# A change to a kernel

A Trainium2 kernel in raw Bass. Each change is traced through the code before it is run; then its result is given, and at the end why.

## The inputs

The reference program's inputs, by name, type and shape:

~~~text
x: float32 [16, 128, 512]
ctx_2048: float32 [16, 128, 512]
L0_xattn_w: float32 [512]
L0_xattn_u: float32 [512]
L0_ffn_gate_w: float32 [512, 16]
L0_ffn_gate_b: float32 [16]
L0_ffn_ew1: float32 [16, 512, 128]
L0_ffn_eb1: float32 [16, 128]
L0_ffn_ew2: float32 [16, 128, 512]
L0_ffn_eb2: float32 [16, 512]
L0_ffn_sw1: float32 [2, 512, 2048]
L0_ffn_sb1: float32 [2, 2048]
L0_ffn_sw2: float32 [2, 2048, 512]
L0_ffn_sb2: float32 [2, 512]
~~~

## The kernel

This version passes the check below. Parts that the changes do not touch are left out, as marked.

~~~python
import concourse.bass as bass
from concourse import mybir
from contextlib import ExitStack
class Steps:
    def __init__(self, sem, names):
        self.sem, self.names = sem, names.split()
    def at(self, round_, name=None):
        n = len(self.names) if name is None else self.names.index(name) + 1
        return round_ * len(self.names) + n
def mixed_layer(nc, x, ctx_in, decay, bonus, gate_w, gate_b, ew1, eb1, ew2, eb2, sw1, sb1, sw2, sb2, out):
    f32, f32r, bf16 = mybir.dt.float32, mybir.dt.float32r, mybir.dt.bfloat16
    i32, u32 = mybir.dt.int32, mybir.dt.uint32
    ALU, ACT, AX = mybir.AluOpType, mybir.ActivationFunctionType, mybir.AxisListType
    P = 128
    B, T, D = x.shape
    E, _, HR = ew1.shape
    S_EXP, _, HS = sw1.shape
    GB = 4
    NQ = B // GB
    TT = 32
    TB = T // TT
    NT = NQ * TB
    QT = GB * T
    NTOK = B * T
    KC = D // P
    CB = D // 32
# ... lines 27 to 29 left out
    NCH = NQ * CH
# ... lines 31 to 37 left out
    RING = 3
# ... lines 39 to 41 left out
    TPE = NTOK // P
# ... lines 43 to 45 left out
    TH = T // 2
    TS = TH + 1
# ... lines 48 to 59 left out
    keep_dram = nc.dram_tensor("rows_kept", (2, P, TB * D), f32, kind="Internal").ap()
# ... lines 61 to 64 left out
    with top:
        def sb(name, shape, dt=f32, where=top):
            return where.enter_context(nc.sbuf_tensor(name, shape, dt))
        def sem(name):
            return top.enter_context(nc.semaphore(name))
# ... lines 70 to 72 left out
        X2 = sb("X2", [P, NQ, TB, D], where=token_mem)
# ... lines 74 to 122 left out
        ident = sb("ident", [P, P])
        tri = sb("tri", [P, P], bf16)
# ... lines 125 to 129 left out
        thr = sb("thr", [P, TPE])
# ... lines 131 to 139 left out
        cap_uw = sb("cap_uw", [P, CW])
        cap = sb("cap", [P, 1])
        shift = sb("shift", [P, 1])
# ... lines 143 to 156 stand in the diff
        rstd = sb("rstd", [P, TB])
        logits = sb("logits", [P, TB, E])
        gates = sb("gates", [P, TB, E])
# ... lines 160 to 162 left out
        gt = sb("gt", [P, E])
        top8 = sb("top8", [P, 8])
        idx8 = sb("idx8", [P, 8], u32)
        idxf = sb("idxf", [P, 2])
        oh = sb("oh", [P, 2, E])
        member = sb("member", [P, E], bf16)
        msum = sb("msum", [P, E], bf16)
# ... lines 170 to 176 left out
        c_all = sb("c_all", [P, NT, 2])
        cnt = sb("cnt", [P, E])
        nt = sb("nt", [P, E])
# ... lines 180 to 190 left out
        bias_s = sb("bias_s", [P, D])
# ... lines 192 to 199 left out
        es = sb("es", [P, CB, TS], where=wkv_mem)
        ev = sb("ev", [P, CB, TS], where=wkv_mem)
        qq = sb("qq", [P, CB, TS], where=wkv_mem)
        pp = sb("pp", [P, CB, TS], where=wkv_mem)
        den = sb("den", [P, CB, TH], where=wkv_mem)
        num = sb("num", [P, CB, TH], where=wkv_mem)
        yy = sb("yy", [P, CB, TH], where=wkv_mem)
        ramp = sb("ramp", [P, T], where=wkv_mem)
# ... lines 208 to 230 left out
        acc = [top.enter_context(nc.psum_tensor(f"acc{i}", [P, D], f32)) for i in range(TB)]
        up = [top.enter_context(nc.psum_tensor(f"up{i}", [P, QT], f32)) for i in range(RING)]
        misc = top.enter_context(nc.psum_tensor("misc", [P, 512], f32))
# ... lines 234 to 262 left out
        x_tile = [sem(f"x_tile{i}") for i in range(TB)]
# ... lines 264 to 275 left out
        w1_hi, w2_hi, h_hi, h_full = sem("w1_hi"), sem("w2_hi"), sem("h_hi"), sem("h_full")
        w1_lo, w2_lo, h_lo = sem("w1_lo"), sem("w2_lo"), sem("h_lo")
        up_done, down_done = sem("up_done"), sem("down_done")
# ... lines 279 to 285 stand in the diff
        b1_ok = sem("b1_ok")
        ln1 = Steps(sem("ln1"), "s0 s1 s2 s3 a0 a1 a2 a3 veps n0 n1 n2 n3")
        early1 = Steps(sem("early1"), "s a veps")
        kn_ok = sem("kn_ok")
        early2 = Steps(sem("early2"), "s a veps")
        tab = Steps(sem("tab"), "wu neg pos down uw cap")
        boost_arg = sem("boost_arg")
        tabs0 = Steps(sem("tabs0"), "keep grow boost")
# ... lines 294 to 308 stand in the diff
        rT, rup, ry = sem("rT"), sem("rup"), sem("ry")
        r2hi, r2lo = sem("r2hi"), sem("r2lo")
        r1, rxc, rhh, rff, rhl, rye = sem("r1"), sem("rxc"), sem("rhh"), sem("rff"), sem("rhl"), sem("rye")
# ... lines 312 to 314 left out
        def need(eng, s, value):
            if not isinstance(value, int) or value > 0:
                eng.wait_ge(s, value)
# ... lines 318 to 396 left out
        def _(sp):
# ... lines 398 to 419 left out
            def load_tiles(tiles):
                rows = slice(tiles[0], tiles[-1] + 1)
                for g in range(GB):
                    sp.dma_start(X2[32 * g:32 * g + 32, 0, rows], xq[0, g, :, rows]).then_inc(x_tile[tiles[0]], 16)
            def load_values(tiles):
                rows = slice(tiles[0], tiles[-1] + 1)
                for g in range(GB):
                    sp.dma_start(vin[32 * g:32 * g + 32, rows], vq[0, g, :, rows]).then_inc(v_tile[tiles[0]], 16)
# ... lines 428 to 442 left out
            for e, row in ((0, bias_s[:]), (1, bias_g[:, 0])):
                sp.dma_start(row, sb2[e:e + 1].broadcast_to([P, D])).then_inc(s_in, 16)
# ... lines 445 to 456 left out
            for q in range(1, NQ):
                last = q == NQ - 1
                c0 = CH * q
                chunks = HOLD - c0 if last else CH
# ... lines 461 to 469 stand in the diff
                    sp.wait_ge(up_done, c0)
                    sp.wait_ge(gate_ps, NQ - 1)
                    sp.wait_ge(keep_out, 32)
                    for e in range(EH):
                        sp.dma_start(e2raw[:, e], ew2[e]).then_inc(e2_in[0], 16)
                rounds = 1 + E // 4 if last else (chunks - 3) // 3
# ... lines 476 to 480 left out
                if last:
# ... lines 482 to 484 left out
                            sp.dma_start(ew1_sb[:, e], ew1_c[e]).then_inc(ew_in, 16)
                        for e in range(EH + 2 * i - 2, EH + 2 * i):
                            sp.dma_start(e2raw[:, e], ew2[e]).then_inc(e2_in[i], 16)
# ... lines 488 to 493 stand in the diff
                    load_w2(c0 + n, c0 + n, n)
                    load_w1(c0 + n + 3, c0 + n + 3, (n + 3) % CH)
# ... lines 496 to 500 left out
            for c in range(HOLD, NCH):
# ... lines 502 to 505 left out
                if c in (HOLD + 4, HOLD + 6):
                    sp.wait_ge(ry, SLOT_TILES)
                    q = (c - HOLD - 4) // 2
                    sp.dma_start(X2[:, q].rearrange("p t d -> p (t d)"), keep_dram[q]).then_inc(keep_in[q], 16)
            for at, q in enumerate(TAIL_QUADS):
# ... lines 511 to 513 left out
                for g in range(GB):
                    sp.dma_start(outq[q, g], X2[32 * g:32 * g + 32, q]).then_inc(out_done, 16)
            for t in range(TB):
                sp.wait_ge(acc_free, TB * (NQ - 1) + len(y_bank) + t + 1)
                for g in (0, 1):
                    sp.dma_start(outq[NQ - 1, g, :, t], X2[32 * g:32 * g + 32, NQ - 1, t]).then_inc(out_done, 16)
            sp.wait_ge(out_done, 16 * GB * (NQ - 1 + TB))
        @block.tensor
        def _(pe):
# ... lines 523 to 526 left out
            def up_product(c, static, q):
# ... lines 528 to 532 left out
                tok = tokens(c)
                for k in range(KC):
                    last = splits(up[slot][:, tok], (w1hi[:, slot, k], w1lo[:, slot, k]),
# ... lines 536 to 540 left out
            def routed_T(s):
# ... lines 542 to 544 left out
                for k in range(KC):
                    last = nc.tensor.transpose(t_bank[i][:, P * k:P * k + P], gathered(s)[:, P * k:P * k + P],
# ... lines 547 to 554 left out
            class step:
                engine = pe
                def __new__(cls, c, static=None):
# ... lines 558 to 572 left out
                    for t in tiles:
                        hh = hhi[:, slot, P * t:P * t + P]
                        if first and q and n == 0:
                            pe.wait_ge(acc_free, TB * (q - 1) + t + 1)
# ... lines 577 to 582 left out
                    for t in tiles:
                        last = nc.tensor.matmul(acc[t][:], hlo[:, slot, P * t:P * t + P], w2hi[:, slot],
# ... lines 585 to 587 left out
                    last.then_inc(down_done, 1)
# ... lines 589 to 591 left out
            def transpose_x(t, rows, bank):
                pe.wait_ge(norm, t + 1)
                for k in range(KC):
                    last = nc.tensor.transpose(bank[:, P * k:P * k + P], rows[:, P * k:P * k + P], ident[:])
                last.then_inc(xT_ps, 1)
            def gate_product(q):
                pe.wait_ge(con.sem, con.at(0, "glo"))
                block_ready(q)
                for k in range(KC):
                    nc.tensor.matmul(misc[:], gw2[:, k], xhi[:, (q + 1) % 2, k], start=k == 0, stop=False)
                    last = nc.tensor.matmul(misc[:], gw2[:, k], xlo[:, (q + 1) % 2, k], start=False, stop=k == KC - 1)
                last.then_inc(gate_ps, 1)
# ... lines 604 to 611 stand in the diff
                nc.tensor.matmul(misc[:, RANK0:RANK0 + E], tri[:], member[:], start=True, stop=False)
                nc.tensor.matmul(misc[:, RANK0:RANK0 + E], ones_bf[:], msum[:], start=False, stop=True)\
                    .then_inc(rank_ps, 1)
            pe.wait_ge(pcon.sem, pcon.at(0, "id"))
            def key_T(i):
                pe.wait_ge(kn_ok, i + 1)
                if i == 2:
                    pe.wait_ge(x2_ok, 1)
                if i == 3:
                    pe.wait_ge(v_ok, TB)
                for k in range(KC):
                    last = nc.tensor.transpose(key_bank[i][:, P * k:P * k + P], kn[:, i, P * k:P * k + P], ident[:])
                last.then_inc(kT_ps, 1)
            def value_T(i):
                pe.wait_ge(v_tile[min(i, 2)], 16 * GB)
                for k in range(KC):
                    last = nc.tensor.transpose(value_bank[i][:, P * k:P * k + P], vin[:, i, P * k:P * k + P], ident[:])
                last.then_inc(vT_ps, 1)
            def result_T(i):
                pe.wait_ge(wkv0.sem, wkv0.at(i, "y"))
                if i in (1, 2):
                    pe.wait_ge(ek_ok, i + 2)
                if i == 3:
                    pe.wait_ge(x2_ok, i)
                rows = flat(den[:])[:, D * (i % 2):D * (i % 2) + D]
                for k in range(KC):
                    last = nc.tensor.transpose(result_bank[i][:, P * k:P * k + P], rows[:, P * k:P * k + P], ident[:])
                last.then_inc(yT_ps, 1)
# ... lines 640 to 647 left out
            pe.wait_ge(uw_in, 16 * 4)
            nc.tensor.transpose(misc[:, 0:2 * CW], wu[:].rearrange("b g c -> b (g c)"),
                                ident[0:2 * CW, 0:2 * CW]).then_inc(uw_ps, 1)
# ... lines 651 to 663 stand in the diff
                pe.wait_ge(pw1_in[p], 16)
                pe.wait_ge(xf_ok, i + 1)
                need(pe, pre_h, n - 2)
                for k in range(KC):
                    last = nc.tensor.matmul(up[n % RING][:, 0:P], early_w1(p)[:, P * k:P * k + P], xf[:, k, P * i:P * i + P],
                                            start=k == 0, stop=k == KC - 1)
                last.then_inc(pre_up, 1)
# ... lines 671 to 673 left out
                pe.wait_ge(pre_h, n + 1)
                nc.tensor.matmul(acc[i][:], hf[:, n % RING, piece(n)], early_w2(p), start=p == 0, stop=False)\
                    .then_inc(pre_down, 1)
# ... lines 677 to 682 stand in the diff
                    key_T(3)
                if n in RESULT_AT:
                    result_T(RESULT_AT[n])
# ... lines 686 to 694 left out
            for q in range(NQ):
# ... lines 696 to 698 left out
                def tile(tb, j, q=q):
                    t = TB * q + tb
                    if j == 0 and q < NQ - 1:
                        pe.wait_ge(gsm.sem, gsm.at(q, "lg"))
                        if not isinstance(t, int) or t:
                            pe.wait_ge(rt.sem, rt.at(t - 1, "rank"))
                        transpose_x(t + TB, xt, misc)
                    if j == 1:
                        if q < NQ - 1:
                            pe.wait_ge(xhi_ok, t + TB + 1)
                            pe.wait_ge(xlo_ok, t + TB + 1)
                        else:
                            pe.wait_ge(gsm.sem, gsm.at(q, "lg"))
                            pe.wait_ge(rt.sem, rt.at(t - 1, "msum"))
                        routing_products(t)
                def late(j):
                    if j == 0:
                        pe.wait_ge(rt.sem, rt.at(NT - 1, "msum"))
# ... lines 717 to 729 left out
                    pe.wait_ge(rt.sem, rt.at(TB * (q + 1) - 1, "rank"))
                    gate_product(q + 1)
            def routed_up(s):
# ... lines 733 to 735 left out
                for k in range(KC):
                    last = nc.tensor.matmul(r_bank[s % 2][:, 0:P], e1[:, s % 3, k], xgT[:, s % 2, k],
# ... lines 738 to 771 left out
            for t in range(TB):
                for c in (NCH - 2, NCH - 1):
                    slot, tok = c % RING, slice(P * t, P * t + P)
                    nc.tensor.matmul(acc[t][:], hhi[:, slot, tok], w2hi[:, slot], start=False, stop=False)
                    nc.tensor.matmul(acc[t][:], hhi[:, slot, tok], w2lo[:, slot], start=False, stop=False)
                    last = nc.tensor.matmul(acc[t][:], hlo[:, slot, tok], w2hi[:, slot], start=False,
# ... lines 778 to 780 left out
        def _(act):
# ... lines 782 to 790 left out
            class step:
                engine = act
                def __new__(cls, c, static=None):
# ... lines 794 to 796 left out
                    bias, tok = b1_col[:, bass.ds(cc, 1)], tokens(c)
                    last = isinstance(c, int) and c == NCH - 1
# ... lines 799 to 817 left out
                act.wait_ge(wkv.sem, wkv.at(r - 2, "den"))
# ... lines 819 to 834 left out
                act.wait_ge(wkv0.sem, wkv0.at(i, "den"))
# ... lines 836 to 843 left out
            def first_grow():
                act.wait_ge(tab.sem, tab.at(0, "down"))
                act.wait_ge(pcon.sem, pcon.at(0, "ramp"))
                for b in range(KC):
                    last = nc.scalar.activation(grow0[:, b], ramp[:], ACT.Exp, scale=w_down[:, CB + b:CB + b + 1])
# ... lines 849 to 857 left out
            def table_relu(b):
                if b == 0:
                    act.wait_ge(tab.sem, tab.at(0))
                    act.wait_ge(con.sem, con.at(0, "cap"))
                ins = nc.scalar.activation(boost[:, b, 1:], ramp[:, 1:], ACT.Relu, bias=cap_uw[:, b:b + 1],
                                           scale=w_pos[:, b:b + 1])
                if b == CB - 1:
                    ins.then_inc(tabs.sem, 1)
# ... lines 866 to 872 left out
                act.wait_ge(gsm.sem, gsm.at(q, "sub"))
# ... lines 874 to 883 left out
            for at, vector in ((0, decay), (CW, bonus)):
                act.dma_start(wu[at + CB:at + CW], vector.rearrange("(b g p) -> b g p", g=GB, p=32)).then_inc(uw_in, 16)
                act.dma_start(wu[at:at + CB], vector.rearrange("(b o p) -> b o p", o=1, p=32)
                              .broadcast_to([CB, GB, 32])).then_inc(uw_in, 16)
# ... lines 888 to 894 left out
            def x_hi_again(i):
                act.wait_ge(xf_ok, i + 1)
                tok = slice(P * i, P * i + P)
                nc.scalar.copy(xhi[:, 1, :, tok], xf[:, :, tok]).then_inc(xhi_ok, 1)
            def pre_gelu(n):
                p = n % PRE
                act.wait_ge(b1_ok, 1)
                act.wait_ge(pre_up, n + 1)
                need(act, pre_down, n - 5)
                nc.scalar.activation(hf[:, n % RING, piece(n)], up[n % RING][:, 0:P], ACT.Gelu,
                                     bias=b1_col[:, p:p + 1]).then_inc(pre_h, 1)
# ... lines 906 to 911 left out
            for b in range(CB // 2 - 1):
# ... lines 913 to 915 left out
            for b in range(CB // 2 - 1, CB):
                table_grow(b)
            for i in range(HT, TB):
# ... lines 919 to 933 stand in the diff
            nc.scalar.preload_act_table_set("natural_log_exp_and_others")
            early_reciprocal(2)
            early_exp(3)
# ... lines 937 to 951 stand in the diff
            x_hi(3, 1, 3, x_bank[3])
            nc.scalar.preload_act_table_set("natural_log_exp_and_others")
            table_boost()
# ... lines 955 to 1009 left out
        def _(dve):
# ... lines 1011 to 1018 left out
            class step:
                engine = dve
                def __new__(cls, c, static=None):
                    static = c if static is None else static
                    slot = static % RING
                    last = isinstance(c, int) and c == NCH - 1
# ... lines 1025 to 1030 left out
                    tok = tokens(c)
# ... lines 1032 to 1043 left out
            def const(ins):
                ins.then_inc(con.sem, 1)
            def after(steps, r, name):
                dve.wait_ge(steps.sem, steps.at(r, name))
            def ln1_stats(q):
                dve.wait_ge(x_in[q], 16 * GB)
                dve.wait_ge(norm, TB * q)
                for tb in range(TB):
                    V.bn_stats(st6[:, tb], X2[:, q, tb]).then_inc(ln1.sem, 1)
                for tb in range(TB):
                    after(ln1, q - 1, f"s{tb}")
                    V.bn_aggr(mv[:, tb], st6[:, tb]).then_inc(ln1.sem, 1)
                after(ln1, q - 1, "a3")
                V.tensor_scalar(veps[:], mv[:, :, 1], EPS, None, ALU.add).then_inc(ln1.sem, 1)
            def ln1_apply(q):
                dve.wait_ge(rstd1, TB + q)
                dve.wait_ge(xn_out, 16 * TB * q)
                dve.wait_ge(xT_ps, TB * q)
                for tb in range(TB):
                    V.tensor_scalar(kn[:, tb], X2[:, q, tb], mv[:, tb, 0:1], rstd[:, tb:tb + 1],
# ... lines 1064 to 1069 stand in the diff
                V.tensor_scalar(veps[:, i:i + 1], mv[:, i, 1:2], EPS, None, ALU.add).then_inc(steps.sem, 1)
            def early_ln1(i):
                dve.wait_ge(x_tile[min(i, 2)], 16 * GB)
                early_stats(early1, i)
            def early_ln1_apply(i):
                dve.wait_ge(rstd1, i + 1)
                V.tensor_scalar(kn[:, i], X2[:, 0, i], mv[:, i, 0:1], rstd[:, i:i + 1],
                                ALU.subtract, ALU.mult).then_inc(kn_ok, 1)
# ... lines 1078 to 1081 left out
            def early_ln2_apply(i):
                dve.wait_ge(rstd2, i + 1)
                dve.wait_ge(kT_ps, i + 1)
                V.tensor_scalar(xn[:, i], X2[:, 0, i], mv[:, i, 0:1], rstd[:, i:i + 1],
                                ALU.subtract, ALU.mult).then_inc(norm, 1)
            def x_lo_again(i):
                dve.wait_ge(xhi_ok, i + 1)
                tok = slice(P * i, P * i + P)
                V.tensor_tensor(xlo[:, 1, :, tok], xf[:, :, tok], f(xhi[:, 1, :, tok]), ALU.subtract)\
                    .then_inc(xlo_ok, 1)
            def edo(ins):
                ins.then_inc(wkv0.sem, 1)
# ... lines 1094 to 1104 left out
            def early_h(i):
                after(tabs0, 0, "boost")
                if i > 1:
                    after(wkv0, i - 2, "y")
                    dve.wait_ge(yT_ps, i - 1)
                edo(V.tensor_tensor(by_group(part(den, i)), by_group(part(ek, i)), early_times(boost0, i), ALU.mult))
            def early_hv(i):
                dve.wait_ge(v_ok, i + 1)
                after(wkv0, i, "h")
                if i > 1:
# ... lines 1115 to 1121 stand in the diff
                    after(wkv0, i - 1, "num")
                    edo(V.tensor_copy(state(es)[:, :, 0:1], state(qq)[:, :, TT:]))
                else:
# ... lines 1125 to 1131 stand in the diff
                edo(V.tensor_tensor(state(ev)[:, :, 1:], state(es)[:, :, 1:], values(i), ALU.mult))
            def early_num(i):
                if i:
                    edo(V.tensor_copy(state(ev)[:, :, 0:1], state(pp)[:, :, TT:]))
                else:
                    edo(V.memset(state(ev)[:, :, 0:1], 0.0))
                after(wkv0, i, "cp")
                edo(V.tensor_tensor_scan(flat(state(pp)), flat(keep1[:]), flat(state(ev)), 0.0, ALU.mult, ALU.add))
# ... lines 1140 to 1150 left out
            def early_add(i):
                dve.wait_ge(yT_ps, i + 1)
                V.tensor_tensor(X2[:, 0, i], X2[:, 0, i], result_bank[i][:], ALU.add).then_inc(x2_ok, 1)
# ... lines 1154 to 1156 left out
            def wkv_key_rows(q, s):
                r, rows = 2 * q + s - 2, bass.ds(TB // 2 * s, TB // 2)
# ... lines 1159 to 1163 left out
                V.transpose(ek[:].rearrange("p c (tb t) -> p c tb t", t=TT),
                            kn[:, rows, :].rearrange("p tb (c k) -> p c tb k", k=32)).then_inc(wt.sem, 1)
            def wkv_value_rows(q, s):
                r, rows = 2 * q + s - 2, bass.ds(TB // 2 * s, TB // 2)
                dve.wait_ge(v_in, 16 * GB * q)
# ... lines 1169 to 1226 left out
            def wkv_back(q, s):
                r, rows = 2 * q + s - 2, bass.ds(TB // 2 * s, TB // 2)
# ... lines 1229 to 1246 left out
            def ln2_quad(q):
                dve.wait_ge(x2_ok, TB + 2 * q)
                after(ln1, q - 1, "n3")
                for tb in range(TB):
                    V.bn_stats(st6[:, tb], X2[:, q, tb]).then_inc(ln2.sem, 1)
                for tb in range(TB):
                    after(ln2, q - 1, f"s{tb}")
                    V.bn_aggr(mv[:, tb], st6[:, tb]).then_inc(ln2.sem, 1)
                after(ln2, q - 1, "a3")
                V.tensor_scalar(veps[:], mv[:, :, 1], EPS, None, ALU.add).then_inc(ln2.sem, 1)
            def ln2_apply(q, tb, t, rows):
                dve.wait_ge(rstd2, TB + q)
                dve.wait_ge(xn_out, 16 * t)
                dve.wait_ge(xT_ps, t)
                V.tensor_scalar(rows, X2[:, q, tb], mv[:, tb, 0:1],
                                rstd[:, bass.ds(tb, 1)], ALU.subtract, ALU.mult).then_inc(norm, 1)
            def x_lo(tb, par, t, bank):
                dve.wait_ge(xhi_ok, t + 1)
                tok = bass.ds(P * tb, P)
                V.tensor_tensor(xlo[:, par, :, tok], bank[:].rearrange("p (k n) -> p k n", k=KC),
                                f(xhi[:, par, :, tok]), ALU.subtract).then_inc(xlo_ok, 1)
            def spread(col):
                return col.unsqueeze(2).broadcast_to([P, TB, E])
            def gate_parts(q):
                dve.wait_ge(gate_ps, q + 1)
                after(con, 0, None)
# ... lines 1273 to 1280 stand in the diff
                V.tensor_tensor(gates[:], logits[:], spread(gmax[:]), ALU.subtract).then_inc(gsm.sem, 1)
            def gates_norm(q):
                dve.wait_ge(gexp, q + 1)
                V.tensor_reduce(gsum[:], gates[:], AX.X, ALU.add).then_inc(gsm.sem, 1)
                after(gsm, q, "sum")
                V.reciprocal(grec[:], gsum[:]).then_inc(gsm.sem, 1)
                after(gsm, q, "rec")
                V.tensor_tensor(gates[:], gates[:], spread(grec[:]), ALU.mult).then_inc(gsm.sem, 1)
            def rdo(ins):
                ins.then_inc(rt.sem, 1)
            def route_pick(q, tb, t):
# ... lines 1292 to 1295 left out
                after(rt, t, "gt")
                apart(dve)
                rdo(V.max(top8[:], gt[:]))
                after(rt, t, "max")
                apart(dve)
                rdo(V.max_index(idx8[:], top8[:], gt[:]))
                after(rt, t, "idx")
                rdo(V.tensor_copy(idxf[:], idx8[:, 0:2]))
# ... lines 1304 to 1310 stand in the diff
                rdo(V.tensor_tensor(member[:], oh[:, 0], oh[:, 1], ALU.add))
            def route_place(t):
                dve.wait_ge(rank_ps, t + 1)
                rdo(V.tensor_tensor(rb[:], misc[:, RANK0:RANK0 + E], ebase[:], ALU.add))
                after(rt, t, "rank")
                for j in range(2):
                    rdo(V.tensor_tensor(rsel[:, j], oh[:, j], rb[:], ALU.mult))
                after(rt, t, "m2")
                rdo(V.tensor_reduce(posf[:], rsel[:], AX.X, ALU.add))
                after(rt, t, "pos")
                need(dve, scat, 32 * t)
# ... lines 1322 to 1344 stand in the diff
            const(V.memset(keep1[:, :, 0:1], 0.0))
            const(V.memset(boost0[:, :, 0:1], 0.0))
            const(V.memset(boost[:, :, 0:1], CAP))
            const(V.memset(cap[:], CAP))
            const(V.memset(shift[:], -SHIFT))
            const(V.memset(carry[:], 0.0))
            after(con, 0, "c0")
            const(V.memset(carry[:, 1:2], 1.0))
# ... lines 1353 to 1359 left out
            def gate_weights():
                dve.wait_ge(pcon.sem, pcon.at(0))
                dve.wait_ge(c_in, 16 * 4)
                after(con, 0, "gz")
                const(V.tensor_copy(gw2[:, :, 0:E], gw_f[:]))
                after(con, 0, "ghi")
                const(V.tensor_tensor(gw2[:, :, 32:32 + E], gw_f[:], f(gw2[:, :, 0:E]), ALU.subtract))
            def shared_bias():
                dve.wait_ge(s_in, 16 * S_EXP)
                const(V.tensor_tensor(bias_s[:], bias_s[:], bias_g[:, 0], ALU.add))
            early_ln1(0)
            tables()
# ... lines 1372 to 1390 stand in the diff
            early_ln1(3)
            early_ev(1)
            early_num(1)
            early_ln1_apply(3)
            early_result(1)
# ... lines 1396 to 1404 stand in the diff
            early_result(2)
# ... lines 1406 to 1414 stand in the diff
            early_result(3)
            x_lo(2, 1, 2, x_bank[2])
            early_add(3)
            early_ln2(3)
            x_lo_again(0)
            early_ln2_apply(3)
# ... lines 1421 to 1427 left out
            for q in range(NQ):
# ... lines 1429 to 1446 left out
                def tile(tb, j, q=q):
# ... lines 1448 to 1451 left out
                        route_pick(q, tb, t)
                    if j == 1:
                        if q < NQ - 1:
# ... lines 1455 to 1469 stand in the diff
                    dve.wait_ge(cnt_ps, 1)
                    dve.wait_ge(cz, 2)
                    cdo(V.tensor_copy(cnt[:], misc[:, 0:E]))
                    after(cph, 0, "cnt")
                    cdo(V.tensor_tensor(cmp[:], cnt[:].unsqueeze(2).broadcast_to([P, E, TPE]),
                                        thr[:].unsqueeze(1).broadcast_to([P, E, TPE]), ALU.is_gt))
                    after(cph, 0, "cmp")
                    cdo(V.tensor_reduce(nt[:], cmp[:], AX.X, ALU.add))
# ... lines 1478 to 1508 left out
                def final(j):
                    if j == 0:
                        dve.wait_ge(rv_ps, 1)
                        V.tensor_copy(rvT[:], misc[0:1, 0:P]).then_inc(tvec.sem, 1)
                        V.tensor_copy(ohT[32:32 + E], misc[32:32 + E, 0:P]).then_inc(tvec.sem, 1)
                        dve.wait_ge(tab_in, 16)
                        V.tensor_copy(ids_f[0:SLOT_TILES], ids_i[0:SLOT_TILES]).then_inc(tvec.sem, 1)
                    if j == 1:
                        dve.wait_ge(ids_ps, 1)
                        dve.wait_ge(bs_ps, 1)
                        V.tensor_copy(xrow[:], misc[:, P:P + NS]).then_inc(tvec.sem, 1)
                        V.tensor_copy(bslot[:], misc[:, 2 * P:2 * P + NS]).then_inc(tvec.sem, 1)
# ... lines 1521 to 1529 left out
            def routed_x(s):
                dve.wait_ge(rT, s + 1)
                need(dve, rup, s - 1)
                V.tensor_copy(xgT[:, s % 2], t_bank[s % 2][:].rearrange("p (k n) -> p k n", k=KC)).then_inc(rxc, 1)
            def routed_h(s):
                i = s % RB
                dve.wait_ge(rhh, s + 1)
                dve.wait_ge(rff, s + 1)
                need(dve, ry, s - 1)
                V.tensor_tensor(rlo[:, s % 2], rf[:, i], f(rhi[:, i]), ALU.subtract).then_inc(rhl, 1)
# ... lines 1540 to 1545 stand in the diff
            routed_h(0)
            for s in range(SLOT_TILES):
                if s + 3 < SLOT_TILES:
# ... lines 1549 to 1573 left out
            for t in range(TB):
                dve.wait_ge(tile_ready, t + 1)
                V.tensor_tensor(X2[:, NQ - 1, t], X2[:, NQ - 1, t], acc[t][:], ALU.add).then_inc(acc_free, 1)
        @block.gpsimd
        def _(pool):
            G = nc.gpsimd
            def const(ins):
                ins.then_inc(pcon.sem, 1)
# ... lines 1582 to 1598 stand in the diff
            const(G.iota(iota_p[:], [[0, 1]], base=0, channel_multiplier=1, allow_small_or_imprecise_dtypes=True))
            const(G.iota(tokid[:], [[P, NT]], base=0, channel_multiplier=1))
            const(G.memset(tok_stage[:], 0))
            const(G.memset(zero_i[:], 0))
            pool.wait_ge(pcon.sem, pcon.at(0))
# ... lines 1604 to 1608 left out
            def rstd_quad(q):
                pool.wait_ge(ln1.sem, ln1.at(q - 1, "veps"))
                G.tensor_tensor(rstd[:], veps[:], neg_half[:], ALU.pow).then_inc(rstd1, 1)
            def rstd_quad2(q):
                pool.wait_ge(ln2.sem, ln2.at(q - 1, "veps"))
                G.tensor_tensor(rstd[:], veps[:], neg_half[:], ALU.pow).then_inc(rstd2, 1)
            def store_rows(t, rows):
                pool.wait_ge(norm, t + 1)
                pool.dma_start(xn_tiles[t], rows).then_inc(xn_out, 16)
            def scatter(t):
                need(pool, scat, 32 * t)
                G.tensor_copy(tok_stage[:], tokid[:, bass.ds(t, 1)]).then_inc(pst, 1)
                pool.wait_ge(pst, t + 1)
                pool.wait_ge(rt.sem, rt.at(t, "pint"))
                apart(pool)
                pool.indirect_dma_start(out=table_dram[:, :], out_offset=bass.IndirectOffsetOnAxis(
                    ap=pos_stage[:, 0:1], axis=0), in_=tok_stage[:], in_offset=None).then_inc(scat, 16)
                pool.indirect_dma_start(out=table_dram[:, :], out_offset=bass.IndirectOffsetOnAxis(
                    ap=pos_stage[:, 1:2], axis=0), in_=tok_stage[:], in_offset=None).then_inc(scat, 16)
            def gather_bias(t):
# ... lines 1629 to 1638 stand in the diff
                pool.wait_ge(steps.sem, steps.at(i, "veps"))
                G.tensor_tensor(rstd[:, i:i + 1], veps[:, i:i + 1], neg_half[:, i:i + 1], ALU.pow).then_inc(done, 1)
            def boost_args():
                pool.wait_ge(pcon.sem, pcon.at(0, "ramp"))
                pool.wait_ge(tab.sem, tab.at(0, "uw"))
                pool.wait_ge(con.sem, con.at(0, "boost0"))
                for b in range(KC):
                    last = G.tensor_scalar(boost0[:, b, 1:], ramp[:, 1:], w_down[:, CB + b:CB + b + 1],
                                           uw[:, CB + b:CB + b + 1], ALU.mult, ALU.add)
                last.then_inc(boost_arg, 1)
                pool.wait_ge(boost_arg, 1)
                G.tensor_scalar(boost0[:, :, 1:], boost0[:, :, 1:], CAP, None, ALU.min).then_inc(boost_arg, 1)
# ... lines 1651 to 1658 stand in the diff
                if i + 1 < TB:
                    rstd_tile(early2, i + 1, rstd2)
            pool.wait_ge(tz, 16)
            for q in range(NQ):
                def head(j, q=q):
# ... lines 1664 to 1666 left out
                    elif j == 0:
                        pool.wait_ge(xT_ps, NT)
                        pool.wait_ge(xn_out, 16 * NT)
                        G.memset(rv[:], 0.0).then_inc(cz, 1)
                        G.memset(ids_f[:], 0.0).then_inc(cz, 1)
                def mid(q=q):
                    rstd_quad2(q + 1)
# ... lines 1674 to 1680 stand in the diff
                def late(j):
                    if j == 2:
                        pool.wait_ge(cph.sem, cph.at(0))
                        pool.wait_ge(scat, 32 * NT)
                        pool.indirect_dma_start(out=ids_i[0:SLOT_TILES, :], out_offset=None, in_=table_rows[:, :],
                                                in_offset=bass.IndirectOffsetOnAxis(
                                                    ap=trow_i[0:SLOT_TILES, 0:1], axis=0)).then_inc(tab_in, 16)
                schedule(q, step, head, lambda s, j: None, mid, tile, late)
            pool.wait_ge(tvec.sem, tvec.at(0))
            def gather(s):
                need(pool, rT, s - XGB + 1)
                pool.indirect_dma_start(out=gathered(s), out_offset=None, in_=xn_dram[:, :],
                                        in_offset=bass.IndirectOffsetOnAxis(ap=xrow[:, s:s + 1], axis=0))\
                    .then_inc(g_in[s % XGB], 16)
            def take_w1(s):
                e = pool.value_load(rvT[0:1, s:s + 1], min_val=0, max_val=E - 1)
                need(pool, rup, s - 2)
                G.tensor_copy(e1[:, s % 3], ew1_sb[:, e]).then_inc(r1, 1)
# ... lines 1699 to 1716 left out
            def gather_rows(k):
# ... lines 1718 to 1720 left out
                for tb in range(TB):
                    pool.indirect_dma_start(out=yg[:, q, j, tb], out_offset=None, in_=y_dram[:, :],
                                            in_offset=bass.IndirectOffsetOnAxis(
# ... lines 1724 to 1746 left out
~~~

## The check

Each version is built for the chip and then run in the instruction-level simulator with its race detector on. The run must end, and the outputs must be finite and agree with the reference within bounds. A version can fail by a data race, a semaphore race, a deadlock, NaN or inf, wrong values, a read of memory that it has not written, or a refusal by the build. The simulator fills memory that was never written with NaN and refuses most reads of bytes that still belong to an earlier tile.

## Change 1, to the kernel above

~~~diff
--- before.py
+++ after.py
@@ -143,14 +143,14 @@
         carry = sb("carry", [P, 2])
         gw_f = sb("gw_f", [P, KC, E])
         gw2 = sb("gw2", [P, KC, P], f32r)
-        sel = sb("sel", [64, E])
         gb_b = sb("gb_b", [P, E])
         b1_rows = sb("b1_rows", [CH, P])
         b1_col = sb("b1_col", [P, CH])
         eb1_at = sb("eb1_at", [64, P])
         lgT = sb("lgT", [64, D])
         bias_g = sb("bias_g", [P, 2, D])
-        bias_at = sb("bias_at", [P, 2], i32)
+        bias_at = sb("bias_at", [P, NT, 2], i32)
+        bias_stage = sb("bias_stage", [P, 2], i32)
         st6 = sb("st6", [P, TB, 6])
         mv = sb("mv", [P, TB, 2])
         veps = sb("veps", [P, TB])
@@ -279,7 +279,7 @@
         acc_free, tile_ready = sem("acc_free"), sem("tile_ready")
         keep_out, keep_in = sem("keep_out"), [sem("keep_in0"), sem("keep_in1")]
         rstd1, rstd2 = sem("rstd1"), sem("rstd2")
-        gexp, xhi_ok, bias_in, s_in = sem("gexp"), sem("xhi_ok"), sem("bias_in"), sem("s_in")
+        gexp, xhi_ok, bias_in, bias_ok, s_in, bst = sem("gexp"), sem("xhi_ok"), sem("bias_in"), sem("bias_ok"), sem("s_in"), sem("bst")
         uw_ps = sem("uw_ps")
         xT_ps, gate_ps, lg_ps, rank_ps = sem("xT_ps"), sem("gate_ps"), sem("lg_ps"), sem("rank_ps")
         b1_ps, cnt_ps, rv_ps, ids_ps, bs_ps = sem("b1_ps"), sem("cnt_ps"), sem("rv_ps"), sem("ids_ps"), sem("bs_ps")
@@ -294,15 +294,15 @@
         rec0 = Steps(sem("rec0"), "ln rec")
         tabs = Steps(sem("tabs"), "grow relu boost keep")
         wt = Steps(sem("wt"), "tk tv")
-        wkv0 = Steps(sem("wkv0"), "es h hv cq sq den ev cp sp num nt nr y")
+        wkv0 = Steps(sem("wkv0"), "es cq sq h hv den ev cp sp num nt nr y")
         wkv = Steps(sem("wkv"), "es h ev hv cq sq den cp sp num nt nr y ty")
         wexp = Steps(sem("wexp"), "e ln rec")
         ln2 = Steps(sem("ln2"), "s0 s1 s2 s3 a0 a1 a2 a3 veps")
         norm, xlo_ok, x2_ok = sem("norm"), sem("xlo_ok"), sem("x2_ok")
-        gsm = Steps(sem("gsm"), "parts lg max sub sum rec gates")
-        rt = Steps(sem("rt"), "gt max idx idxf c e bi o1 o2 mem rank m1 m2 pos pint pall msum bias0 bias1 bias2")
+        gsm = Steps(sem("gsm"), "parts high lg max sub sum rec gates")
+        rt = Steps(sem("rt"), "gt max idx idxf c e bi o1 o2 mem rank m1 m2 pos pint pall msum")
         con = Steps(sem("con"), "keep0 keep1 first0 boost0 cap shift c0 c1 half ms ones o16 gz qz pz ghi glo shb")
-        pcon = Steps(sem("pcon"), "ramp id0 tri0 sel0 id tri sela selb ie eb thr ip tok stage z")
+        pcon = Steps(sem("pcon"), "ramp id0 tri0 id tri ie eb thr ip tok stage z")
         cph = Steps(sem("cph"), "cnt cmp nt tend fin etile move es ctiles ts trow0 rve eq trow oh tri mul shift row")
         tvec = Steps(sem("tvec"), "rvT ohT idf xrow bs")
         pst, cz = sem("pst"), sem("cz")
@@ -461,9 +461,6 @@
                 for n in range(3):
                     load_w2(c0 + n, c0 + n, n)
                     load_w1(c0 + n + 3, c0 + n + 3, n + 3)
-                if q in (1, 2):
-                    sp.wait_ge(acc_free, TB * q)
-                    sp.dma_start(keep_dram[q - 1], X2[:, q - 1].rearrange("p t d -> p (t d)")).then_inc(keep_out, 16)
                 if last:
                     sp.wait_ge(xT_ps, NT)
                     sp.wait_ge(xn_out, 16 * NT)
@@ -488,6 +485,10 @@
                 else:
                     with sp.Fori(1, rounds) as i:
                         three(i)
+                if q in (1, 2):
+                    sp.wait_ge(acc_free, TB * q)
+                    sp.wait_ge(bias_ok, 3 * TB * q)
+                    sp.dma_start(keep_dram[q - 1], X2[:, q - 1].rearrange("p t d -> p (t d)")).then_inc(keep_out, 16)
                 if q + 2 < NQ:
                     load_quad(q + 2)
                 for n in range(3 * rounds, chunks):
@@ -604,8 +605,8 @@
             def gate_transpose(q):
                 pe.wait_ge(gsm.sem, gsm.at(q, "parts"))
                 for tb in range(TB):
-                    last = nc.tensor.matmul(misc[:, E * tb:E * tb + E], lgT[:, P * tb:P * tb + P], sel[:],
-                                            start=True, stop=True)
+                    last = nc.tensor.transpose(misc[:, 64 * tb:64 * tb + 64], lgT[:, P * tb:P * tb + P],
+                                               ident[0:64, 0:64])
                 last.then_inc(lg_ps, 1)
             def routing_products(t):
                 pe.wait_ge(rt.sem, rt.at(t, "mem"))
@@ -651,13 +652,12 @@
             key_T(0)
             for i in range(TB):
                 value_T(i)
+            result_T(0)
             key_T(1)
-            result_T(0)
             pe.wait_ge(pcon.sem, pcon.at(0, "tri"))
             pe.wait_ge(c_in, 16 * 4)
             pe.wait_ge(tab.sem, tab.at(0, "wu"))
             nc.tensor.transpose(misc[:, 0:CH], b1_rows[:], ident[0:CH, 0:CH]).then_inc(b1_ps, 1)
-            key_T(2)
             early_x(0)
             def pre_up_product(n):
                 i, p = divmod(n, PRE)
@@ -677,6 +677,7 @@
             pe.wait_ge(ek_ok, HT)
             pe.wait_ge(v_ok, HT + 1)
             pre_up_product(0)
+            key_T(2)
             pre_up_product(1)
             for n in range(N0):
                 if n == 2:
@@ -919,15 +920,18 @@
                 early_values(i)
             act.wait_ge(b1_ps, 1)
             nc.scalar.copy(b1_col[:], misc[:, 0:CH]).then_inc(b1_ok, 1)
-            for b in range(CB - 4):
+            for b in range(4):
                 table_relu(b)
             x_full(0)
+            for b in range(4, 7):
+                table_relu(b)
             early_exp(2)
-            for b in range(CB - 4, CB):
-                table_relu(b)
             early_reciprocal(1)
-            for n in range(6):
+            for n in range(3):
                 pre_gelu(n)
+            for n in range(3, 6):
+                pre_gelu(n)
+                table_relu(n + 4)
             x_full(1)
             pre_gelu(6)
             pre_gelu(7)
@@ -937,15 +941,20 @@
             pre_gelu(8)
             x_hi_again(0)
             pre_gelu(9)
+            table_relu(10)
             x_hi_again(1)
             pre_gelu(10)
+            table_relu(11)
             for n in range(11, 13):
                 pre_gelu(n)
+                table_relu(n + 1)
             nc.scalar.preload_act_table_set("natural_log_exp_and_others")
             early_reciprocal(3)
             x_hi(2, 1, 2, x_bank[2])
             pre_gelu(13)
+            table_relu(14)
             pre_gelu(14)
+            table_relu(15)
             for n in range(15, N0):
                 pre_gelu(n)
                 split_w1(n - 15, n - 15)
@@ -1064,6 +1073,8 @@
                                     ALU.subtract, ALU.mult).then_inc(ln1.sem, 1)
             def early_stats(steps, i):
                 V.bn_stats(st6[:, i], X2[:, 0, i]).then_inc(steps.sem, 1)
+                early_moments(steps, i)
+            def early_moments(steps, i):
                 after(steps, i, "s")
                 V.bn_aggr(mv[:, i], st6[:, i]).then_inc(steps.sem, 1)
                 after(steps, i, "a")
@@ -1115,7 +1126,7 @@
                     after(wkv0, i - 2, "y")
                 edo(V.scalar_tensor_tensor(out=part(num, i), in0=part(den, i), scalar=TOP, in1=values(i),
                                            op0=ALU.min, op1=ALU.mult))
-            def early_den(i):
+            def early_scan(i):
                 after(tabs0, 0, "keep")
                 after(con, 0, "keep1")
                 if i:
@@ -1125,7 +1136,8 @@
                     edo(V.memset(state(es)[:, :, 0:1], 0.0))
                 after(wkv0, i, "cq")
                 edo(V.tensor_tensor_scan(flat(state(qq)), flat(keep1[:]), flat(state(es)), 0.0, ALU.mult, ALU.add))
-                after(wkv0, i, "sq")
+            def early_den(i):
+                after(wkv0, i, "hv")
                 edo(V.scalar_tensor_tensor(out=part(den, i), in0=part(den, i), scalar=TOP,
                                            in1=state(qq)[:, :, 0:TT], op0=ALU.min, op1=ALU.add))
             def early_ev(i):
@@ -1273,8 +1285,11 @@
                 V.tensor_copy(lgT[:], misc[0:64]).then_inc(gsm.sem, 1)
             def gates_max(q):
                 dve.wait_ge(lg_ps, q + 1)
-                V.tensor_tensor(logits[:], misc[:, 0:TB * E].rearrange("p (t e) -> p t e", e=E),
+                both = misc[:, 0:64 * TB].rearrange("p (t e) -> p t e", e=64)
+                V.tensor_tensor(logits[:], both[:, :, 0:E],
                                 gb_b[:].unsqueeze(1).broadcast_to([P, TB, E]), ALU.add).then_inc(gsm.sem, 1)
+                after(gsm, q, "high")
+                V.tensor_tensor(logits[:], logits[:], both[:, :, 32:32 + E], ALU.add).then_inc(gsm.sem, 1)
                 after(gsm, q, "lg")
                 V.tensor_reduce(gmax[:], logits[:], AX.X, ALU.max).then_inc(gsm.sem, 1)
                 after(gsm, q, "max")
@@ -1304,7 +1319,7 @@
                 rdo(V.tensor_copy(c_all[:, t] if isinstance(t, int) else c_all[:, t, :], top8[:, 0:2]))
                 after(rt, t, "idxf")
                 rdo(V.tensor_copy(e_all[:, t] if isinstance(t, int) else e_all[:, t, :], idxf[:]))
-                rdo(V.tensor_copy(bias_at[:], idxf[:]))
+                rdo(V.tensor_copy(bias_at[:, t] if isinstance(t, int) else bias_at[:, t, :], idxf[:]))
                 for j in range(2):
                     rdo(V.tensor_scalar(oh[:, j], iota_e[:], idxf[:, j:j + 1], None, ALU.is_equal))
                 after(rt, t, "o2")
@@ -1322,23 +1337,25 @@
                 rdo(V.tensor_copy(pos_stage[:], posf[:]))
                 rdo(V.tensor_copy(pos_all[:, t] if isinstance(t, int) else pos_all[:, t, :], posf[:]))
                 rdo(V.tensor_tensor(msum[:], msum[:], member[:], ALU.add))
-            def route_bias(q, tb, t):
-                rows = X2[:, q, tb]
+            def route_bias(q, t):
+                rows = X2[:].rearrange("p q t d -> p (q t) d")[:, t]
+                gate = c_all[:].rearrange("p n j -> p (n j)")
                 dve.wait_ge(bias_in, 32 * (t + 1))
+                need(dve, acc_free, TB * q)
                 for j in range(2):
                     if j:
-                        after(rt, t, "bias0")
-                    rdo(V.scalar_tensor_tensor(out=rows, in0=bias_g[:, j], scalar=top8[:, j:j + 1], in1=rows,
-                                               op0=ALU.mult, op1=ALU.add))
+                        dve.wait_ge(bias_ok, 3 * t + 1)
+                    V.scalar_tensor_tensor(out=rows, in0=bias_g[:, j], scalar=gate[:, bass.ds(2 * t + j, 1)], in1=rows,
+                                           op0=ALU.mult, op1=ALU.add).then_inc(bias_ok, 1)
                 after(con, 0, "shb")
-                after(rt, t, "bias1")
-                rdo(V.tensor_tensor(rows, rows, bias_s[:], ALU.add))
+                dve.wait_ge(bias_ok, 3 * t + 2)
+                V.tensor_tensor(rows, rows, bias_s[:], ALU.add).then_inc(bias_ok, 1)
             def split_e2(e):
                 dve.wait_ge(r2hi, e2_order.index(e) + 1)
                 V.tensor_tensor(e2lo[:, e], e2raw[:, e], f(e2hi[:, e]), ALU.subtract).then_inc(r2lo, 1)
             def take_block(q):
                 dve.wait_ge(down_done, CH * (q + 1))
-                after(rt, TB * (q + 1) - 1, "bias2")
+                dve.wait_ge(bias_ok, 3 * (TB * (q + 1) - 1))
                 for t in range(TB):
                     V.tensor_tensor(X2[:, q, t], X2[:, q, t], acc[t][:], ALU.add).then_inc(acc_free, 1)
             const(V.memset(keep[:, :, 0:1], 0.0))
@@ -1372,19 +1389,23 @@
             early_ln1_apply(0)
             early_ln1(1)
             early_es(0)
+            early_scan(0)
             early_h(0)
             early_hv(0)
             early_den(0)
-            early_ln1_apply(1)
             early_ev(0)
             early_num(0)
             early_result(0)
-            early_ln1(2)
+            early_ln1_apply(1)
+            dve.wait_ge(x_tile[2], 16 * GB)
+            V.bn_stats(st6[:, 2], X2[:, 0, 2]).then_inc(early1.sem, 1)
             early_add(0)
             early_ln2(0)
+            early_moments(early1, 2)
+            early_ln2_apply(0)
             early_ln1_apply(2)
-            early_ln2_apply(0)
             early_es(1)
+            early_scan(1)
             early_h(1)
             early_hv(1)
             early_den(1)
@@ -1396,9 +1417,10 @@
             early_es(2)
             early_add(1)
             early_ln2(1)
+            early_scan(2)
+            early_ln2_apply(1)
             early_h(2)
             early_hv(2)
-            early_ln2_apply(1)
             early_den(2)
             early_ev(2)
             early_num(2)
@@ -1406,9 +1428,10 @@
             early_es(3)
             early_add(2)
             early_ln2(2)
+            early_scan(3)
+            early_ln2_apply(2)
             early_h(3)
             early_hv(3)
-            early_ln2_apply(2)
             early_den(3)
             early_ev(3)
             early_num(3)
@@ -1455,15 +1478,18 @@
                             if q:
                                 dve.wait_ge(up_done, CH * q)
                             x_lo(tb, q % 2, t + TB, misc)
+                        if not isinstance(t, int) or t:
+                            route_bias(q, t - 1)
                     if j == 2:
                         route_place(t)
-                        route_bias(q, tb, t)
                     if isinstance(tb, int) and tb == TB - 1 and q + 2 < NQ:
                         if j == 2:
                             ln1_stats(q + 2)
                 def late(j):
                     if j == 1:
                         slots()
+                    if j == 2:
+                        route_bias(NQ - 1, NT - 1)
                 def cdo(ins):
                     ins.then_inc(cph.sem, 1)
                 def slots():
@@ -1540,6 +1566,7 @@
             routed_x(0)
             routed_x(1)
             dve.wait_ge(down_done, HOLD)
+            dve.wait_ge(bias_ok, 3 * NT)
             for t in range(len(y_bank)):
                 V.tensor_tensor(X2[:, NQ - 1, t], X2[:, NQ - 1, t], y_bank[t][:], ALU.add).then_inc(acc_free, 1)
             routed_x(2)
@@ -1582,17 +1609,11 @@
             const(G.iota(ramp[:], [[1, T]], base=0, channel_multiplier=0, allow_small_or_imprecise_dtypes=True))
             const(G.memset(ident[:], 0.0))
             const(G.memset(tri[:], 1.0))
-            const(G.memset(sel[:], 0.0))
-            pool.wait_ge(pcon.sem, pcon.at(0, "sel0"))
+            pool.wait_ge(pcon.sem, pcon.at(0, "tri0"))
             const(G.affine_select(out=ident[:], in_=ident[:], compare_op=ALU.not_equal, fill=1.0, base=0,
                                   pattern=[[-1, P]], channel_multiplier=1))
             const(G.affine_select(out=tri[:], in_=tri[:], compare_op=ALU.is_gt, fill=0.0, base=0,
                                   pattern=[[1, P]], channel_multiplier=-1))
-            const(G.affine_select(out=sel[:], in_=sel[:], compare_op=ALU.not_equal, fill=1.0, base=0,
-                                  pattern=[[-1, E]], channel_multiplier=1))
-            pool.wait_ge(pcon.sem, pcon.at(0, "sela"))
-            const(G.affine_select(out=sel[:], in_=sel[:], compare_op=ALU.not_equal, fill=1.0, base=-32,
-                                  pattern=[[-1, E]], channel_multiplier=1))
             const(G.iota(iota_e[:], [[1, E]], base=0, channel_multiplier=0, allow_small_or_imprecise_dtypes=True))
             const(G.iota(ebase[:], [[NTOK, E]], base=0, channel_multiplier=0, allow_small_or_imprecise_dtypes=True))
             const(G.iota(thr[:], [[P, TPE]], base=0, channel_multiplier=0, allow_small_or_imprecise_dtypes=True))
@@ -1629,10 +1650,15 @@
                 pool.wait_ge(rt.sem, rt.at(t, "bi"))
                 if isinstance(t, int) and t == 0:
                     pool.wait_ge(con.sem, con.at(0, "shb"))
+                else:
+                    pool.wait_ge(bias_ok, 3 * t)
+                at = bias_at[:].rearrange("p n j -> p (n j)")
+                G.tensor_copy(bias_stage[:], at[:, bass.ds(2 * t, 2)]).then_inc(bst, 1)
+                pool.wait_ge(bst, t + 1)
                 apart(pool)
                 for j in range(2):
                     pool.indirect_dma_start(out=bias_g[:, j], out_offset=None, in_=eb2[:, :],
-                                            in_offset=bass.IndirectOffsetOnAxis(ap=bias_at[:, j:j + 1], axis=0))\
+                                            in_offset=bass.IndirectOffsetOnAxis(ap=bias_stage[:, j:j + 1], axis=0))\
                         .then_inc(bias_in, 16)
             pool.wait_ge(con.sem, con.at(0, "half"))
             def rstd_tile(steps, i, done):
@@ -1651,8 +1677,8 @@
             rstd_tile(early1, 0, rstd1)
             boost_args()
             rstd_tile(early1, 1, rstd1)
+            rstd_tile(early2, 0, rstd2)
             rstd_tile(early1, 2, rstd1)
-            rstd_tile(early2, 0, rstd2)
             rstd_tile(early1, 3, rstd1)
             for i in range(TB):
                 store_rows(i, xn[:, i])
@@ -1674,7 +1700,7 @@
                 def tile(tb, j, q=q):
                     if j == 0 and q < NQ - 1:
                         store_rows(TB * (q + 1) + tb, xt)
-                    if j == 0:
+                    if j == 1:
                         gather_bias(TB * q + tb)
                     if j == 2:
                         scatter(TB * q + tb)
~~~

### Trace

1. Hunks in order.
- Buffers: `sel` goes, `bias_at` becomes `[P, NT, 2]`, `bias_stage` is new.
- Semaphores: `bias_ok` and `bst` are new.
- Steps: `wkv0` is reordered; `gsm` gains "high"; `rt` loses bias0..2; `pcon` loses four names.
- SP: the `keep_dram` store moves behind the `three` rounds and gains a `bias_ok` wait.
- PE: `gate_transpose` uses transposes into `misc[:, 0:64*TB]`; `result_T(0)` goes before `key_T(1)`; `key_T(2)` goes after `pre_up_product(0)`.
- ACT: the `table_relu` calls are spread out.
- DVE: `early_moments` and `early_scan` are split out; `gates_max` uses two adds; `route_bias` runs one tile late; `take_block` has a new wait; the early order changes; there is a late(2) call and a `bias_ok` wait before `y_bank`.
- Pool: `sel` building goes; `gather_bias` is staged and moved to j == 1; `rstd_tile(early2, 0)` comes earlier.

2. Counted names. `pcon` increments are ramp, ident, tri, two selects, iota_e, ebase, thr, iota_p, tokid, tok_stage and zero_i: 12, against 12 names. `rt`: `route_pick` gives gt, max, idx, idxf, c, e, bi, o1, o2, mem (10) and `route_place` gives rank, m1, m2, pos, pint, pall, msum (7): 17 names. `gsm`: parts, high, lg, max, sub, sum, rec, gates: 8 and 8.

3. Gate logits. The new transpose takes `lgT[:, P*tb:P*tb+P]`, [64, 128], with a 64x64 identity and gives [128, 64], all f32. Four outputs fill columns 0..255 of one bank. Could they destroy live columns? `gate_product` has just written all of `misc`, and "parts" guards the read of it. Row 32+e lands in column 64tb+32+e, so the second add supplies the low weight part that `sel` used to sum. Each add has one PSUM input, as the Trainium skill's PSUM page requires for VectorE. The second waits for "high" before reading `logits`. PE reuses `misc` only after "lg", the later of the two reads. Closed.

4. `early_scan`. DVE issues es, cq, sq, h, hv, den, ev and so on for each of rounds 0 to 3, matching the new names. Round 2 is `early_es(2)`, `early_scan(2)`, `early_h(2)`, `early_hv(2)`, `early_den(2)`. Does den read `qq` unfenced? `after(wkv0, i, "hv")` counts past "sq". Carry-in reads old `qq` after `after(wkv0, i - 1, "num")`. Round 0 waits for the tabs0 "keep" count, which precedes "boost". Closed.

5. Early statistics. `early1` has 6 counts after tiles 0 and 1; the loose `bn_stats` makes 7, and `early_moments(early1, 2)` waits for 2*3+1 = 7, then makes 8 and 9. The tile is guarded by `x_tile[2]`. Pool now waits early1(1), early2(0), early1(2). DVE makes early2(0) before moments 2, then `early_ln2_apply(0)` needs rstd2 = 1 and kT_ps 1. No cycle. Later, rstd2(1) follows `store_rows(0)`, needing norm 1, already given; rstd2(2) follows `store_rows(1)`, needing norm 2 from `early_ln2_apply(1)`, which precedes `early_ln2(2)`.

6. PE reorder. `result_T(0)` waits y(0); DVE now applies ln1 for tile 1 only after `early_result(0)`. A cycle would exist if ACT ran `early_exp(1)` before `early_reciprocal(0)`. Those two calls lie in ACT lines left out, so nothing printed shows that order. Printed PE and DVE orders agree with each other: y(0), then kn_ok 2, then `key_T(1)`.

7. Banks in that reorder. Is `key_bank[1]` the bank of `result_bank[0]`? In the passing order `result_T(0)` followed `key_T(1)` with only y(0) as guard, and y(0) needed no exp of tile 1; sharing would already have raced. `key_T(2)` waits `x2_ok` 1, so it may share with `result_bank[0]`, and that wait still holds. Could it now hit a pending `up[0]`? The passing `pre_up_product(0)` followed `key_T(2)` with ek_ok only at HT. A shared bank would need ek_ok 3, yet ACT did `x_full(0)` before `early_exp(2)`, and pre-up carries no such wait; so the banks differ, provided HT is below 3. That last value is left out, though TB is 4 and `range(HT, TB)` is a half split by its name.

8. Does moving `key_T(2)` deadlock? PE needs xf_ok 1, from `x_full(0)`, which ACT does before `early_exp(2)`. kn_ok 3 and x2_ok 1 come from DVE before `early_es(1)`. Then exp(2), reciprocal(1) and `pre_gelu(0)` follow. Closed.

9. `table_relu`. CB is D/32. The calls name 0-3, 4-6, 7, 8, 9, 10, 11, 12, 13, 14, 15. With b = 15 the `tabs` increment fires if CB is 16. The old `range(CB - 4)` form gave the same set, and `acc` [P, D] f32 in one 2 KiB bank agrees with D = 512. All come before `table_boost()`. The ScalarE page of the Trainium skill says relu sits in every table set, so mixing it with Gelu gives right values.

10. Delayed bias, first trips. Tile 0: DVE picks, then at j == 1 skips the bias. Pool stages columns 0:2, bst = 1, gathers, bias_in reaches 32. Tile 1: Pool waits bias_ok 3; DVE at j == 1 runs `route_bias(q, 0)`: bias_in 32, increments 1, 2, 3 with waits at 1 and 2. Pool then overwrites `bias_stage` and `bias_g`. Old DMA reads of the stage are ordered by bias_in then bias_ok. DVE never waits for gather 1 before making 3. Middle tile 5: Pool waits 15, made by `route_bias(1, 4)`. No cycle.

11. The scalar comes from `c_all`, column 2t+j. It is written as "c" before "bi"; the gather waits "bi" and bias_in orders DVE behind it. `top8` may be overwritten meanwhile, but is no longer read here. The f32 [P, 1] operand is legal.

12. Accumulation into X2. `take_block(0)` waits bias_ok 3*(4-1) = 9, the tiles 0..2. Tile 3 gets its bias in quad 1, behind `need(dve, acc_free, 4)`. Would that hang? Only if `take_block(0)` came after tile 0 of quad 1. The call site is left out, but PE's first down product of quad 1 waits acc_free 1, placing it early. Last: late(2) runs tile NT-1, bias_in 32*NT; bias_ok reaches 3*NT before the `y_bank` adds.

13. SP store. For q = 1 it waits acc_free 4 and bias_ok 12, the latter made in quad 1 at tile 0. The rounds before it have loaded most of that quad's weights, so DVE can get there. The last quad waits keep_out 32 before its own store position: a hang if the last q were 2. The test `q in (1, 2)` would be idle for NQ = 3, which points to NQ at least 4; both stores then precede it.

14. The riskiest new access is the `bias_g` overwrite, closed by `pool.wait_ge(bias_ok, 3 * t)`. The new order around `key_T(1)` rests on an ACT order that is not printed. No printed line yields a fault, so the forecast is a pass.

Verdict before the run: it passes the check (chance of passing: 82 in 100).

### Result

The version passed the check. It also gave the right result on a Trainium2 chip.

## Why change 1 passed

A near version deadlocked:

~~~text
DeadlockException: Deadlock detected!
simulate(): machine quiescent with 10 timeline(s) still parked — deadlock:
  The program has branches, so an instruction said to be still to come may never run.
  Core 0: DVE is stuck at I-11780 (TensorTensor, kernel.py:1571): bias_ok (Sem195) is 45 and must be >= 48. Everything found on this core that adds to it has run; DVE I-11611 (TensorTensor, kernel.py:1352) is the last in program order.
  Core 0: PL is stuck at I-14033 (FusedRegOps, just before kernel.py:1724): rup (Sem235) is 2 and must be >= 3. PE I-4806 (Matmult, kernel.py:738) would add 1, but comes 4 instructions after I-4802, where PE is stuck; 44 more instructions would add to it.
[cut]
~~~

From that version to this one:

~~~diff
--- before.py
+++ after.py
@@ -1489,5 +1489,5 @@
                     if j == 1:
                         slots()
-                    if j == 3:
+                    if j == 2:
                         route_bias(NQ - 1, NT - 1)
                 def cdo(ins):
~~~

The bias of each tile is now added one tile late, inside the next tile's `j == 1` slot, so the last tile has no successor to carry it. `late` must issue it: `if j == 2: route_bias(NQ - 1, NT - 1)`. The `y_bank` adds on the same DVE queue wait for `dve.wait_ge(bias_ok, 3 * NT)`.

The near version differs only in testing `j == 3` there. Its message shows `bias_ok` at 45 where 48 is required, with every found adder already run. So NT is 16: fifteen tiles gave three increments each, and the sixteenth gave none. The call was never issued. The caller of `late` is left out, but the printed Pool `late` does its work at `j == 2`, which fits indices ending at 2. Pool stands at `rup` 2 of 3, likely because DVE never reaches `routed_x(2)`.

The deciding rule is from the code and the message: a wait needs as many issued increments as it names. For the other tiles, `pool.wait_ge(bias_ok, 3 * t)` protects the staged indices and `bias_g`, and the gate is taken from `c_all`, which keeps one pair per tile, whereas `top8` is overwritten. This version ran correctly in the simulator and on the chip.

The trace in hindsight. The forecast was right. Step 12 decided it: late(2) brings `bias_ok` to 3*NT before the `y_bank` adds. Step 14 named another place, the `bias_g` overwrite, as riskiest.

Step 1 is false in "`pcon` loses four names": the diff drops three, sel0, sela and selb, from 15 names to the 12 that step 2 counts.

Step 13 is false in "would be idle for NQ = 3": with NQ = 3 the loop gives q = 1 and 2, and `q in (1, 2)` is true for both.

The near run's 48 gives NT = 16, so with TB = 4 NQ is 4, and both keep stores precede the last quad's wait. Steps 6 and 7 rested on left-out ACT order and bank names, step 9 on CB = 16, and step 12 on unseen callers of `take_block` and `late`. The pass settles those doubts for the simulator; the chip run gave the right result too.

To carry over. When per-tile work is moved into the following tile's slot, check that the last tile's share is issued in a slot index the scheduler really calls, and count the increments against the final wait.
